# A change to a kernel

A Trainium2 kernel in raw Bass. Each change is traced through the code before it is run; then its result is given, and at the end why.

## The inputs

From the reference program:

~~~python
kernel_name = 'mk_decoder_preln_d2_seqx_r4_6d35db'
~~~

The reference program's inputs, by name, type and shape:

~~~text
x: float32 [16, 256, 256]
ctx_1024: float32 [16, 77, 256]
mask_BxS2_bk1: bool [16, 77]
mask_SxS2_bk1: bool [256, 77]
L0_attn_w_qkv: float32 [256, 768]
L0_attn_b_qkv: float32 [768]
L0_attn_w_out: float32 [256, 256]
L0_attn_b_out: float32 [256]
L0_xattn_Wq: float32 [256, 256]
L0_xattn_bq: float32 [256]
L0_xattn_Wk: float32 [256, 256]
L0_xattn_bk: float32 [256]
L0_xattn_Wv: float32 [256, 256]
L0_xattn_bv: float32 [256]
L0_xattn_Wo: float32 [256, 256]
L0_xattn_bo: float32 [256]
L0_ffn_w1: float32 [8, 256, 512]
L0_ffn_b1: float32 [8, 512]
L0_ffn_w2: float32 [8, 512, 512]
L0_ffn_b2: float32 [8, 512]
L0_ffn_w3: float32 [8, 512, 256]
L0_ffn_b3: float32 [8, 256]
L0_ffn_gate_w: float32 [256, 8]
L0_ffn_gate_b: float32 [8]
L1_attn_Wq: float32 [256, 256]
L1_attn_Wk: float32 [256, 256]
L1_attn_Wv: float32 [256, 256]
L1_attn_Wo: float32 [256, 256]
L1_xattn_Wq: float32 [256, 256]
L1_xattn_bq: float32 [256]
L1_xattn_Wk: float32 [256, 256]
L1_xattn_bk: float32 [256]
L1_xattn_Wv: float32 [256, 256]
L1_xattn_bv: float32 [256]
L1_xattn_Wo: float32 [256, 256]
L1_xattn_bo: float32 [256]
L1_ffn_w_gate: float32 [768, 256]
L1_ffn_w_up: float32 [768, 256]
L1_ffn_w_down: float32 [256, 768]
~~~

## The kernel

This version passes the check below. Parts that the changes do not touch are left out, as marked.

~~~python
import concourse.bass as bass
from concourse import mybir
from contextlib import ExitStack, contextmanager
F32 = mybir.dt.float32
F32R = mybir.dt.float32r
BF16 = mybir.dt.bfloat16
I16 = mybir.dt.int16
U16 = mybir.dt.uint16
U8 = mybir.dt.uint8
I32 = mybir.dt.int32
U32 = mybir.dt.uint32
ALU = mybir.AluOpType
ACT = mybir.ActivationFunctionType
AX = mybir.AxisListType
B, S, D = 16, 256, 256
S2 = 77
S2P = S2 + 1
H = 16
HD = D // H
P = 128
KC = D // P
ST = S // P
TILES = B * ST
EPS = 1e-5
MASKED = -float(2 ** 100)
# ... lines 26 to 32 left out
def semaphores(nc, phase):
    taken = []
    def sem(name):
        taken.append(nc.alloc_semaphore(f"{phase}_{name}"))
# ... lines 37 to 40 left out
def inverse_deviation(nc, pool, ln, par, chain, n, done):
    nc.gpsimd.tensor_tensor(ln["var_eps"][par][:], ln["mv"][par][:, :, 1], ln["eps"][:], ALU.add).then_inc(chain, 1)
    pool.wait_ge(chain, n + 1)
    nc.gpsimd.tensor_tensor(ln["rstd"][par][:], ln["var_eps"][par][:], ln["half"][:], ALU.pow).then_inc(done, 1)
def gate(engine, passed):
    engine.sem_inc(passed, 1)
# ... lines 47 to 66 left out
PAIRS_H = H // 2
NQ = H // 4
MAXW = 72
LEAST_SCORE = -3.0e38
class Layer:
    def __init__(self, kind, w, context, masks, masks_T):
        self.kind, self.w, self.context, self.masks, self.masks_T = kind, w, context, masks, masks_T
        self.cross = kind in ("cross_pad", "cross_mask")
        self.biased = w["bq"] is not None
        self.nk = S2 if self.cross else S
        self.nkc = S2P if self.cross else S
        self.ktiles = 1 if self.cross else ST
        self.krows = S2 if self.cross else P
        self.pairs = GROUP[kind]
        self.groups = PAIRS_H // self.pairs
        if kind == "window":
            w1 = P + R
            self.direct = [(0, 0, w1, 0), (1, S - w1, w1, w1)]
            self.shifted = [(0, 0, w1, 0), (1, S - w1, w1, w1)]
            self.queries = [(0, 2, S - w1, w1, 0)]
        elif kind == "causal":
            self.direct = [(1, 0, S, 0), (0, 0, P, S)]
            self.shifted = [(1, P, P, 0), (0, 0, S, P)]
            self.queries = [(P, 1, 0, P, 0), (0, 1, 0, S, P)]
        else:
            self.direct = [(0, 0, S2P, 0), (1, 0, S2P, S2P)]
            self.shifted = [(0, 0, S, 0)]
            self.queries = [(0, 1, 0, S, 0)]
        self.cut = kind in ("window", "causal")
        self.width1 = sum(n for _, _, n, _ in self.direct)
        self.width2 = sum(n for _, _, n, _ in self.shifted)
R = 32
LOGITS, RANKS = 160, 176
NE, FH = 8, 512
TM = 128
MT = (2 * B * S + NE * (TM - 1)) // TM
# ... lines 103 to 105 left out
class Route:
    def __init__(self, nc, ctx, a, room):
        def sb(name, shape, dt):
            return ctx.enter_context(nc.sbuf_tensor(f"moe_{name}", shape, dt))
# ... lines 110 to 122 left out
        self.rows = [room[:, i * ST * D:(i + 1) * ST * D].rearrange("p (s d) -> p s d", s=ST) for i in range(4)]
        self.rowsT = room[:, 4 * ST * D:4 * ST * D + KC * S].rearrange("p (k t) -> p k t", k=KC)
        self.weight, self.bias = a["L0_ffn_gate_w"], a["L0_ffn_gate_b"]
        self.slots_dram = nc.dram_tensor("moe_slots_dram", [SLOTS, D], F32).ap()
        self.y_dram = nc.dram_tensor("moe_y_dram", [MT * TM, D], F32).ap()
    def spare(self, n):
        return self.slots_dram[NE * REGION + n * TM:NE * REGION + n * TM + TM, :].rearrange("(s p) d -> p s d", p=P)
# ... lines 130 to 136 stand in the diff
    XN_RING = 4 if route else 1
    tag = layers_in[0].kind
    with ExitStack() as ctx:
        def sb(name, shape, dt):
            return ctx.enter_context(nc.sbuf_tensor(f"{tag}_{name}", shape, dt))
        def pb(name, shape):
            return ctx.enter_context(nc.psum_tensor(f"{tag}_{name}", shape, F32))
        sem = ctx.enter_context(semaphores(nc, tag))
# ... lines 145 to 151 left out
        masked = sb("masked", [P, 8, S], BF16)
        m_tok = sb("m_tok", [P, 2, 2, 4, ST], F32)
# ... lines 154 to 162 left out
        if merge:
            got = [sb(f"got{i}", [P, ST, 2, D], F32) for i in range(2)]
            got_pos = [sb(f"got_pos{i}", [P, ST, 2], U32) for i in range(2)]
        if tail or route:
            last_ln = layernorm_tiles(lambda name, shape, dt: sb(f"last_{name}", shape, dt))
            last_xn = [sb("last_xn", [P, ST, D], F32)[:]] if tail else route.rows
# ... lines 169 to 191 left out
        for L in layers_in:
# ... lines 193 to 212 left out
                L.pad_u8 = sb("pad_u8", [P, B, S2], U8)
                L.padT_u8 = sb("padT_u8", [S2, B], U8)
                L.pad_rows = sb("pad_rows", [P, B, S2P], BF16)
                L.padT = sb("padT", [S2, B], F32)
                L.pad_now = [sb(f"pad_now{i}", [P, S2P], BF16) for i in range(2)]
        ps1 = pb("ps1", [P, 2, 512])
# ... lines 219 to 221 left out
        loaded = [sem(f"loaded{i}") for i in range(NL)]
# ... lines 223 to 234 left out
        dve_passed = sem("dve_passed")
# ... lines 236 to 238 left out
        biased = sem("biased")
# ... lines 240 to 243 left out
        pad_ready = sem("pad_ready")
# ... lines 245 to 256 left out
        s1_mm = sem("s1_mm")
        s1_max = sem("s1_max")
# ... lines 259 to 298 left out
        slots_cast = sem("slots_cast")
        noted = sem("noted")
        total_mm = sem("total_mm")
        table = sem("table")
        ends = sem("ends")
        zeroed = sem("zeroed")
        shifted_gates = sem("shifted_gates")
# ... lines 306 to 312 stand in the diff
        bank = lambda k: misc[:, k, :]
        xT_ps = bank(0).rearrange("p (k t) -> p k t", k=KC)
        q_ps = bank(1).rearrange("p (k t) -> p k t", k=KC)
        o_heads = misc[:, :, :].rearrange("p s (h d) -> p (s h) d", d=VW)
        rows_of = (slice(0, 64), slice(64, 128))
        STACK_DMAS = 8
        CTX_COPIES = (CTX_TILES + 1) // 2 * len(crosses)
        ctx_ps = lambda n: (ps2[:, 0, :], ps2[:, 1, :], pso[:, 1, :])[n % 3].rearrange("p (k t) -> p k t", k=KC)
        def k_ps(L):
            return bank(0)[:, 0:KC * L.nk].rearrange("p (k t) -> p k t", k=KC)
        def v_ps(L):
            return bank(1)[:, 0:L.ktiles * D].rearrange("p (k h d) -> p (k h) d", k=L.ktiles, d=HD)
        def steps(engine, step):
            done = 0
            for r in range(NL):
                first, turns = B * r + 4, 5
                if merge and r == 0:
                    turns = 4
                if tail and r == NL - 1:
# ... lines 332 to 344 left out
        def in_merge(ref, lead):
            return bool(merge) and ref + lead < B
        def in_tail(ref, lag):
            return bool(tail or route) and N - B <= ref - lag < N
# ... lines 349 to 354 left out
        def layer_at(ref, lag=0):
            return layers_in[(ref - lag) // B]
        def before(t, ref, lag):
            r = (ref - lag) // B
            return sum(L.groups for L in layers_in[0:r]) * B + (t - lag - r * B) * layers_in[r].groups
        def upto(t, ref, lag, n=1):
# ... lines 361 to 363 left out
        def row_of(i, s):
            return x_sb[:, bass.ds(i * ST + s, 1), :].squeeze(1)
# ... lines 366 to 368 left out
        def x_at(t, ref):
            r = ref // B
            return x_sb[:, bass.ds((t - r * B) * ST, ST), :]
        def item(t, ref):
            return t - (ref // B) * B
        with nc.Block() as block:
            @block.sync
            def _(sp):
                def load_layer(r):
                    L, w = layers_in[r], layers_in[r].w
                    for name, tile in (("wq", L.wq), ("wk", L.wk), ("wv", L.wv), ("wo", L.wo)):
                        sp.dma_start(tile[:], w[name].rearrange("(k p) n -> p k n", p=P)).then_inc(loaded[r], 16)
                        if L.biased and name != "wo":
                            bias = {"wq": L.bq, "wk": L.bk, "wv": L.bv}[name]
                            with nc.allow_non_contiguous_dma(reason="a bias a partition"):
                                sp.dma_start(bias[:], w["b" + name[1]].rearrange("(k p) -> p k", p=P)).then_inc(loaded[r], 16)
                    if L.biased:
                        sp.dma_start(L.bo[:], w["bo"].rearrange("(o n) -> o n", o=1)).then_inc(loaded[r], 16)
                    if L.kind == "cross_mask":
                        sp.dma_start(L.mask_u8[:], L.masks.rearrange("(s p) k -> p s k", p=P)).then_inc(loaded[r], 16)
# ... lines 389 to 396 stand in the diff
                    x_view, _, x_second, x_loaded = load
                    sp.dma_start(x_sb[:, ST:TILES // 4, :], x_view[:, ST:TILES // 4, :]).then_inc(x_second, 16)
                if merge:
                    sp.wait_ge(got_in[0], 64)
                for L in crosses:
                    whole = CTX_TILES - 1
                    sp.dma_start(L.ctx_rows[:, 0:whole, :],
                                 L.context[0:whole * P, :].rearrange("(t p) d -> p t d", p=P)).then_inc(ctx_loaded, 16)
                    sp.dma_start(L.ctx_rows[0:B * S2 - whole * P, whole, :], L.context[whole * P:B * S2, :])\
# ... lines 406 to 408 left out
                if load:
                    for n in range(1, 4):
                        quarter = slice(n * TILES // 4, (n + 1) * TILES // 4)
                        sp.dma_start(x_sb[:, quarter, :], x_view[:, quarter, :]).then_inc(x_loaded, 16)
                if route:
                    with nc.allow_non_contiguous_dma(reason="eight columns"):
                        sp.dma_start(gate_w[:], route.weight.rearrange("(k p) e -> p k e", p=P)).then_inc(route_loaded, 16)
                        sp.dma_start(gate_b[:], route.bias.rearrange("(o e) -> o e", o=1).to_broadcast([P, NE]))\
                          .then_inc(route_loaded, 16)
                def halve_masks():
                    for r, L in enumerate(layers_in):
                        if L.mask_key is None:
                            continue
                        sp.wait_ge(scaled[r], 1)
                        nat = L.mask_nat[-1][:]
                        for part in rows_of:
                            for half in range(2):
                                sp.dma_start(L.mask_key[part, half, :], nat[rows_of[half], :]).then_inc(halved, 16)
                def store(t, ref):
                    e, par = tail_item(t, 4), ref % 2
                    sp.wait_ge(added, t - 3)
                    sp.dma_start(tail.rows_dram[:, bass.ds(e * ST, ST), :], x_sb[:, bass.ds(e * ST, ST), :])\
                      .then_inc(last_stored[par], 16)
                def step(t, ref):
                    par = ref % 2
                    if tail and in_tail(ref, 4):
# ... lines 435 to 443 left out
                    nk = layer_at(ref).nk
                    for hf in range(2):
                        if hf == 0:
                            sp.wait_ge(q_lo, t + 1)
                            sp.wait_ge(q_hi, t + 1)
                        if active(ref, 2):
                            C = layer_at(ref, 2)
                            sp.wait_ge(s2_mm, before(t, ref, 2) + C.groups // 2 * (hf + 1))
                        elif active(ref, 1):
                            sp.wait_ge(s1_mm, layer_at(ref, 1).groups // 2 * hf + 1)
                        pairs = slice(4 * hf, 4 * hf + 4)
                        for n in range(4):
                            rows = slice(n, n + 4 * 31 + 1, 4)
                            sp.dma_start(q_pair[par][rows, pairs, :].bitcast(F32),
                                         q_parts[par][:, n % 2, hf, :].bitcast(F32)).then_inc(stacked[hf], 16)
                        if hf == 0:
                            sp.wait_ge(k_lo, t + 1)
                            sp.wait_ge(k_hi, t + 1)
                        for n in range(4):
                            rows = slice(n, n + 4 * 31 + 1, 4)
                            sp.dma_start(k_pair[par][rows, pairs, 0:nk].bitcast(F32),
                                         k_parts[par][:, n // 2, hf, 0:nk].bitcast(F32)).then_inc(stacked[hf], 16)
                steps(sp, step)
                if route:
                    sp.wait_ge(ends, 1)
                    for e in range(NE):
                        at = sp.value_load(end_row[0:1, e:e + 1], min_val=0, max_val=SLOTS - TM)
                        sp.dma_start(route.slots_dram[bass.ds(at, TM), :].rearrange("(s p) d -> p s d", p=P), route.zeros[:])\
# ... lines 472 to 475 left out
            def _(pool):
                nc.gpsimd.memset(ln["eps"][:], EPS)
                nc.gpsimd.memset(ln["half"][:], -0.5).then_inc(pool_chain, 1)
                for L in layers_in:
                    if not L.biased:
# ... lines 481 to 483 left out
                pool.sem_inc(begun, 1)
                def constants():
                    nc.gpsimd.memset(ones_row[:], 1.0)
                    nc.gpsimd.memset(m_cols[:].bitcast(F32), 0.0)
                    nc.gpsimd.memset(m_rows[:].bitcast(F32), 0.0)
                    for L in layers_in:
# ... lines 490 to 497 stand in the diff
                    op.then_inc(last_chain, 1)
                    pool.wait_ge(last_chain, 1)
                    selected = 0
                    for L in layers_in:
                        if L.kind == "window":
                            w1 = P + R
                            for first, off in ((0, 0), (w1, R)):
                                m = L.mask_nat[0][:, first:first + w1]
                                nc.gpsimd.affine_select(out=m, in_=m, compare_op=ALU.is_ge, fill=MASKED,
# ... lines 507 to 510 left out
                                nc.gpsimd.affine_select(out=m, in_=m, compare_op=ALU.is_ge, fill=MASKED,
# ... lines 512 to 514 left out
                        if L.kind == "causal":
                            for m, sign in zip(L.mask_nat, (1,)):
                                nc.gpsimd.affine_select(out=m[:, P:3 * P], in_=m[:, P:3 * P], compare_op=ALU.is_ge, fill=MASKED,
# ... lines 518 to 544 left out
                def add_bias(t, ref):
# ... lines 546 to 548 left out
                    gate(pool, pool_passed)
                    row = in_x(t, ref)
                    for s in range(ST):
                        op = nc.gpsimd.tensor_tensor(row(t, s), row(t, s), L.out_bias[:], ALU.add)
                    op.then_inc(biased, 1)
                def gather(t, ref):
# ... lines 555 to 558 left out
                    nc.gpsimd.tensor_copy(got_pos[par][:], merge.pos[:, bass.ds(t * ST, ST), :]).then_inc(got_at, 1)
# ... lines 560 to 567 left out
                def scatter(t, ref):
# ... lines 569 to 572 left out
                    nc.gpsimd.tensor_copy(route.slot[:, bass.ds(e * ST, ST), :], slot_f[:]).then_inc(slots_cast, 1)
                    pool.wait_ge(rank_mm, e + 1)
                    nc.gpsimd.tensor_tensor(route.filled[:], route.filled[:], both[par][:, 0], ALU.add).then_inc(count_one, 1)
                    pool.wait_ge(count_one, e + 1)
                    nc.gpsimd.tensor_tensor(route.filled[:], route.filled[:], both[par][:, 1], ALU.add).then_inc(counted, 1)
# ... lines 578 to 584 left out
                def note(t, ref):
# ... lines 586 to 589 left out
                    nc.gpsimd.tensor_copy(route.best[:, bass.ds(e * ST, ST), :], best8[:, :, 0:2]).then_inc(noted, 1)
                def cut(t, ref, qd):
# ... lines 592 to 594 left out
                    pool.wait_ge(expd, before(t, ref, 2) + 2 * qd + 2)
                    gate(pool, pool_passed)
                    if L.kind == "window":
# ... lines 598 to 604 left out
                        gate(pool, pool_passed)
# ... lines 606 to 616 left out
                def step(t, ref):
                    par = ref % 2
                    if active(ref, 0):
                        L = layer_at(ref)
                        if L.cross:
# ... lines 622 to 624 left out
                            if ref >= 2:
                                pool.wait_ge(v_mm, t - 1)
                                gate(pool, pool_passed)
                            nc.gpsimd.tensor_copy(L.ctx_b[par][:], L.ctxT[:, :, bass.ds(item(t, ref) * S2, S2)])\
                              .then_inc(ctx_ready, 1)
                    for i in range(PAIRS_H):
                        if i % 2 and active(ref, 2) and layer_at(ref, 2).cut:
                            cut(t, ref, i // 2)
                        if i == (4 if ref == 0 else 1) and active(ref, 0) and layer_at(ref).biased:
# ... lines 634 to 638 left out
                        if i == 4 and in_tail(ref, 4):
                            e = tail_item(t, 4)
                            pool.wait_ge(last_stat, e + 1)
                            if tail:
                                inverse_deviation(nc, pool, last_ln, 0, last_chain, e + 1, last_scaled)
                            else:
                                wait(pool, last_normed, e)
                                inverse_deviation(nc, pool, last_ln, 0, last_chain, e * 2 + 1, last_chain)
                                pool.wait_ge(last_chain, e * 2 + 3)
                                nc.gpsimd.tensor_tensor(minus_mean[:], last_ln["mv"][0][:, :, 0], last_ln["rstd"][0][:], ALU.mult)\
                                  .then_inc(mean_scaled, 1)
                                pool.wait_ge(mean_scaled, e + 1)
                                nc.gpsimd.tensor_tensor(minus_mean[:], minus_mean[:], minus_one[:], ALU.mult)\
                                  .then_inc(last_scaled, 1)
# ... lines 653 to 661 stand in the diff
                    if active(ref, 0):
                        pool.wait_ge(v_ev, t + 1)
                        if active(ref, 2):
                            pool.wait_ge(pv_mm, (t - 1) * NQ)
                        gate(pool, pool_passed)
                        kr, kt = L.krows, L.ktiles
                        nc.gpsimd.tensor_copy(v_aug[par][0:kr, 0:kt].rearrange("p k h d -> p (k h) d")[:, :, 0:HD],
# ... lines 669 to 671 left out
                if merge:
# ... lines 673 to 678 left out
                if merge:
# ... lines 680 to 687 left out
            def _(dve):
                def scale_layer(r):
                    L = layers_in[r]
                    dve.wait_ge(loaded[r], 16 * n_load[r])
                    op = nc.vector.tensor_scalar(L.wq[:], L.wq[:], HD ** -0.5, None, ALU.mult)
                    if L.biased:
                        op = nc.vector.tensor_scalar(L.bq[:], L.bq[:], HD ** -0.5, None, ALU.mult)
                    if L.kind == "cross_mask":
                        nc.vector.tensor_scalar(L.mask_nat[0][:].rearrange("p (s k) -> p s k", s=ST)[:, :, 0:S2],
# ... lines 697 to 705 stand in the diff
                    L = layers_in[r]
                    if L.biased:
                        n = with_bias.index(L)
                        if n:
                            dve.wait_ge(bias_mm, n)
                        nc.vector.tensor_copy(bv_wide[:], L.bv[:].unsqueeze(2).to_broadcast([P, KC, P])).then_inc(widened, 1)
                        dve.wait_ge(bias_mm, n + 1)
                        nc.vector.tensor_copy(L.out_bias[:], pso[:, r, 0:D]).then_inc(bias_done, 1)
                def low_part(parts, psum, bias, high, done, t, nk):
                    dve.wait_ge(high, t + 1)
                    for k in range(KC):
                        op = nc.vector.scalar_tensor_tensor(parts[:, 1, k, 0:nk], psum[:, k, :], bias[:, k:k + 1],
                                                            parts[:, 0, k, 0:nk].bitcast(F32), ALU.add, ALU.subtract)
                    op.then_inc(done, 1)
                def split_max(t, ref, lag, hf):
                    i = t - lag
                    n = i * 2 + hf
                    L = layer_at(ref, lag)
                    dve.wait_ge(s1_max, before(t, ref, lag) + L.groups // 2 * (hf + 1))
                    if ref - lag >= 1:
                        dve.wait_ge(m_mm, n - 1)
                    cols = m_cols[:, hf].rearrange("p s c -> p c s")
                    for ab in range(2):
                        op = nc.vector.tensor_copy(cols[:, 64 * ab:64 * ab + 4, :], m_tok[:, hf, ab])
                    op.then_inc(m_hi, 1)
                    dve.wait_ge(m_hi, n + 1)
                    for ab in range(2):
                        op = nc.vector.tensor_tensor(cols[:, 64 * ab + 4:64 * ab + 8, :], m_tok[:, hf, ab],
                                                     cols[:, 64 * ab:64 * ab + 4, :].bitcast(F32), ALU.subtract)
                    op.then_inc(m_lo, 1)
                def row_max(t, ref, i):
                    L = layer_at(ref, 1)
                    if i % L.pairs:
# ... lines 739 to 760 stand in the diff
                    dve.wait_ge(proj_mm, d + 1)
                    if layer_at(ref, lag).biased:
                        dve.wait_ge(biased, biased_upto(d, ref - lag))
                    x = x_at(d, ref - lag)
                    nc.vector.tensor_tensor(x, x, bank(1).rearrange("p (s n) -> p s n", s=ST), ALU.add).then_inc(added, 1)
                def biased_upto(d, dref):
                    r = dref // B
                    return d + 1 - B * sum(not L.biased for L in layers_in[0:r])
# ... lines 769 to 771 left out
                def find_best(t, ref):
# ... lines 773 to 775 left out
                    gate_step(e, 1, nc.vector.tensor_tensor(gates[:], seen_at[:, 0], gate_b[:].unsqueeze(1).to_broadcast([P, ST, NE]),
                                                            ALU.add))
# ... lines 778 to 783 left out
                def choose(t, ref):
# ... lines 785 to 788 left out
                    gate_step(e, 5, nc.vector.tensor_tensor(hot[par][:].rearrange("p s k e -> p (s k) e"),
                                                            iota_e[:].unsqueeze(1).to_broadcast([P, ST * 2, NE]),
                                                            best_f[:].rearrange("p s k -> p (s k)").unsqueeze(2)
                                                            .to_broadcast([P, ST * 2, NE]), ALU.is_equal))
                    nc.vector.tensor_tensor(both[par][:], hot[par][:, :, 0], hot[par][:, :, 1], ALU.add).then_inc(chosen, 1)
                def place(t, ref):
# ... lines 795 to 797 left out
                    nc.vector.tensor_tensor(hot[par][:], hot[par][:], seen_at[:, 1].unsqueeze(2).to_broadcast([P, ST, 2, NE]),
                                            ALU.mult).then_inc(slot_chain, 1)
                    dve.wait_ge(slot_chain, e + 1)
                    nc.vector.reduce_sum(slot_f[:].rearrange("p s k -> p (s k)"), hot[par][:].rearrange("p s k e -> p (s k) e"), AX.X)\
                      .then_inc(placed, 1)
                def tile_table():
# ... lines 804 to 811 left out
                    te, row = (room[:, 2 * MT * NE + n * MT:2 * MT * NE + n * MT + MT] for n in range(2))
                    by_tile = lambda m: m[:].unsqueeze(1).to_broadcast([P, MT, NE])
                    total = bank(1)[:, 0:NE]
                    dve.wait_ge(total_mm, 1)
                    nc.vector.tensor_copy(end_row[:], total).then_inc(ends, 1)
# ... lines 817 to 839 left out
                def merge_rows(t, ref, n):
# ... lines 841 to 847 left out
                    row = row_of(t, s)
# ... lines 849 to 851 left out
                def stats(t, ref):
# ... lines 853 to 857 left out
                    if load and ref in (0, 1, 4):
                        dve.wait_ge(load[{0: 1, 1: 2, 4: 3}[ref]], 48 if ref == 4 else 16)
                    statistics(nc, dve, ln, ref % 2, in_x(t, ref), bn, dve_passed, stat, t)
                def step(t, ref):
# ... lines 862 to 869 left out
                    for i in range(PAIRS_H):
                        if i == 6 and active(ref, 3):
                            dve.wait_ge(o_mm, t - 2)
                            nc.vector.reciprocal(recip[:].unsqueeze(2), o_heads[:, :, HD:HD + 1]).then_inc(recip_done, 1)
# ... lines 874 to 948 left out
            def _(act):
# ... lines 950 to 954 left out
                def max_rows(t, lag, hf):
                    act.wait_ge(m_mm, (t - lag) * 2 + hf + 1)
                    nc.scalar.activation(m_rows[0:MAXW, hf, :], bank(0)[0:MAXW, 0:S], ACT.Copy).then_inc(m_ev, 1)
                def exponentials(t, ref, i):
# ... lines 959 to 963 left out
                    act.wait_ge(s2_mm, before(t, ref, 2) + i // L.pairs + 1)
# ... lines 965 to 1030 left out
                def step(t, ref):
# ... lines 1032 to 1039 left out
                    for i in range(PAIRS_H):
# ... lines 1041 to 1071 left out
                        if i == 1 and active(ref, 0):
                            L = layer_at(ref)
                            if active(ref, 2):
                                for hf in range(2):
                                    act.wait_ge(stacked[hf], (t - 1) * 16 * STACK_DMAS)
# ... lines 1077 to 1081 left out
                        if i == 2 and active(ref, 0):
                            L = layer_at(ref)
                            high_part(k_parts[par], k_ps(L), L.bk, k_mm, k_hi, t, L.nk)
# ... lines 1085 to 1096 left out
            def _(pe):
                def turn_context():
                    n = 0
                    for L in crosses:
                        pe.wait_ge(ctx_loaded, 32 * len(crosses))
                        for first in range(0, CTX_TILES, 2):
                            if n >= 3:
                                pe.wait_ge(ctx_copied, n - 2)
                            for t in (first, first + 1):
                                cols = min(P, B * S2 - t * P)
                                for k in range(KC):
                                    op = nc.tensor.transpose(ctx_ps(n)[:, k, (t - first) * P:(t - first) * P + cols],
                                                             L.ctx_rows[0:cols, t, k * P:k * P + P], ident[0:cols, 0:cols])
                            op.then_inc(ctx_turned, 1)
                            n += 1
                def bias_product(r):
                    L = layers_in[r]
                    if L.biased:
# ... lines 1115 to 1119 left out
                            nc.tensor.matmul(pso[:, r, 0:D], bv_wide[:, k, :], L.wo[:, k, :], start=(k == 0), stop=False)
                        nc.tensor.matmul(pso[:, r, 0:D], ones_row[:], L.bo[:], start=False, stop=True).then_inc(bias_mm, 1)
                def scores(t, ref, i):
                    L = layer_at(ref, 1)
                    if i % L.pairs:
                        return
                    par = (ref - 1) % 2
# ... lines 1127 to 1149 stand in the diff
                    if i % L.pairs:
                        return
                    par, hf, kr = ref % 2, i // 4, L.krows
                    if i % 4 == 0:
                        pe.wait_ge(m_ev, (t - 2) * 2 + hf + 1)
                    wait(pe, expd, before(t, ref, 2) + i // L.pairs)
                    fresh = True
                    if L.mask_key is not None:
                        for half in range(2):
                            for ab in range(2):
                                dst = ps2[0:kr, ab, 0:2 * S].rearrange("p (j t) -> p j t", j=2)
                                m = L.mask_key[rows_of[ab], half, :].unsqueeze(1).to_broadcast([64, 2, S])
                                nc.tensor.matmul(dst, eye[rows_of[ab], half, 0:kr], m, start=(half == 0), stop=False,
                                                 skip_group_check=True)
                        fresh = False
                    for j in range(L.pairs):
                        for n, (q0, tiles, hop, nq, col) in enumerate(L.queries):
                            for ab in range(2):
                                dst = ps2[0:kr, ab, j * L.width2 + col:j * L.width2 + col + tiles * nq]
                                m = m_rows[rows_of[ab], hf, q0:q0 + nq].unsqueeze(1)
                                if tiles == 2:
                                    m = bass.AP(m.tensor, m.offset, [list(m.ap[0]), [hop, 2], [1, nq]])
                                nc.tensor.matmul(dst.rearrange("p (s t) -> p s t", s=tiles), selects[rows_of[ab], i % 4 + j, 0:kr],
                                                 m, start=(fresh and j == 0 and n == 0), stop=False, skip_group_check=True)
                    for j in range(L.pairs):
                        for kt, q0, nq, col in L.shifted:
                            for ab in range(2):
                                op = nc.tensor.matmul(ps2[0:kr, ab, j * L.width2 + col:j * L.width2 + col + nq],
                                                      k_pair[par][rows_of[ab], i + j, kt * P:kt * P + kr],
                                                      q_pair[par][rows_of[ab], i + j, q0:q0 + nq],
                                                      start=False, stop=True, skip_group_check=True)
                    op.then_inc(s2_mm, 1)
                def pv(t, ref, lag, qd):
# ... lines 1183 to 1186 left out
                    else:
                        pe.wait_ge(expd, before(t, ref, lag) + (qd + 1) * (2 // L.pairs))
# ... lines 1189 to 1193 left out
                    for m, (kt, q0, nq, col) in enumerate(order):
                        for j in range(4):
                            dst = pso[32 * j:32 * j + 32, qd // 2, (qd % 2) * S:(qd % 2) * S + S]
                            op = nc.tensor.matmul(dst[:, q0:q0 + nq], v_aug[par][0:kr, kt, 4 * qd + j, :],
                                                  prob[0:kr, qd % 2, j // 2, j % 2, col:col + nq],
                                                  start=(m == 0), stop=(m == len(order) - 1), skip_group_check=True)
# ... lines 1200 to 1217 left out
                def ranks(t, ref):
# ... lines 1219 to 1223 left out
                    nc.tensor.matmul(out, row_before[:], both[par][:].rearrange("p s e -> p (s e)"), start=True, stop=False,
                                     skip_group_check=True)
                    nc.tensor.matmul(out.rearrange("p (s e) -> p s e", e=NE), route.ones[:],
                                     route.filled[:].unsqueeze(1).to_broadcast([P, ST, NE]), start=False, stop=False,
                                     skip_group_check=True)
                    nc.tensor.matmul(out[:, NE:2 * NE], ones_b[:], both[par][:, 0], start=False, stop=True,
                                     skip_group_check=True).then_inc(rank_mm, 1)
                def max_out(t, lag, hf):
                    pe.wait_ge(m_lo, (t - lag) * 2 + hf + 1)
# ... lines 1233 to 1375 left out
TS = TM // P
RING = 4
# ... lines 1378 to 1386 left out
def experts(nc, a, ident, ffn, route):
    with ExitStack() as ctx:
        def sb(name, shape, dt):
            return ctx.enter_context(nc.sbuf_tensor(f"moe_{name}", shape, dt))
        sem = ctx.enter_context(semaphores(nc, "moe"))
# ... lines 1392 to 1394 left out
        with ExitStack() as inner:
            def isb(name, shape, dt):
                return inner.enter_context(nc.sbuf_tensor(f"moe_{name}", shape, dt))
            def ipb(name, banks):
                return inner.enter_context(nc.psum_tensor(f"moe_{name}", [P, banks, 512], F32))
            weights = [isb(f"weights{i}", [P, WPACK], F32) for i in range(RING)]
            rows = [isb(f"rows{i}", [P, TS, D], F32) for i in range(RING)]
# ... lines 1402 to 1410 left out
            turned, copied, l1, act1, l2, act2, l3, y_done = (
# ... lines 1412 to 1436 left out
            with nc.Block() as block:
                @block.sync
                def _(sp):
                    def tile(j, r, uses):
# ... lines 1441 to 1446 left out
                        sp.dma_start(weights[r][:], a["moe_w"][bass.ds(e, 1)].squeeze(0)).then_inc(w_in[r], 16)
# ... lines 1448 to 1455 left out
                def _(pool):
# ... lines 1457 to 1464 left out
                def _(pe):
                    def turn_rows(j, r, uses):
# ... lines 1467 to 1471 left out
                        op.then_inc(turned, 1)
# ... lines 1473 to 1481 left out
                    def tile(j, r, uses):
                        _, w2, w3, _, _, _ = views(weights[r])
# ... lines 1484 to 1514 left out
                def _(act):
# ... lines 1516 to 1531 left out
                def _(dve):
                    def columns(j):
                        dve.wait_ge(turned, j + 1)
                        nc.vector.tensor_copy(rowsT[:].rearrange("p k t -> p (k t)"), turned_ps[:, 0, 0:KC * TM]).then_inc(copied, 1)
                    def tile(j, r, uses):
# ... lines 1537 to 1544 left out
                        nc.vector.tensor_tensor(y[r][:], y_ps[:, r % YR, 0:TS * D].rearrange("p (s d) -> p s d", s=TS),
                                                b3.unsqueeze(1).to_broadcast([P, TS, D]), ALU.add).then_inc(y_done, 1)
# ... lines 1547 to 1575 left out
                    def rescale(m):
                        nc.vector.tensor_tensor(blocks(m), blocks(m), each(wscale, m), ALU.mult).then_inc(raw_quant, 1)
# ... lines 1578 to 1592 left out
FI = 768
# ... lines 1594 to 1604 left out
class FfnWeights:
    def __init__(self, nc, ctx):
        self.turned = ctx.enter_context(nc.sbuf_tensor("ffn_weights", [P, 3, FI // P * D], F32))
        self.gate = self.turned[:, 0, :].rearrange("p (k f) -> p k f", k=KC)
# ... lines 1609 to 1622 left out
def quantised_ffn(nc, x_sb, ident, weights, x_peak, x_dram, out_dram):
    with ExitStack() as ctx:
        def sb(name, shape, dt):
            return ctx.enter_context(nc.sbuf_tensor(f"ffn_{name}", shape, dt))
        sem = ctx.enter_context(semaphores(nc, "ffn"))
# ... lines 1628 to 1697 left out
        with nc.Block() as block:
            @block.sync
            def _(sp):
# ... lines 1701 to 1709 left out
            def _(pool):
# ... lines 1711 to 1724 left out
            def _(dve):
# ... lines 1726 to 1730 left out
                def across(stage, n):
                    dve.wait_ge(turned_top[stage], 1)
                    link(nc.vector.reduce_max(row_top[0:n, stage:stage + 1], turned_ps[0:n, 0:P], AX.X))
                    nc.vector.tensor_scalar(spread[0:n, stage, 0:n], ident[0:n, 0:n], row_top[0:n, stage:stage + 1], None,
                                            ALU.mult).then_inc(spread_top[stage], 1)
# ... lines 1736 to 1743 left out
                nc.vector.reduce_max(top[:, X_:X_ + 1], x_peak[:], AX.X).then_inc(found[0], 1)
# ... lines 1745 to 1750 left out
                for c in range(NCH):
# ... lines 1752 to 1754 left out
                    nc.vector.tensor_scalar(x_chunk(c), x_chunk(c), -ROUND, QMAX, ALU.add, ALU.min).then_inc(x_ready, 1)
# ... lines 1756 to 1759 left out
                nc.vector.reduce_max(top[:, GATE:GATE + 1], peak[:, 0, :], AX.X).then_inc(found[1], 1)
# ... lines 1761 to 1773 left out
                for n in range(NG):
# ... lines 1775 to 1778 left out
                    nc.vector.tensor_tensor(group(n), gate_q[n % 2][:], sig_q[n % 2][:], ALU.mult).then_inc(gated, 1)
# ... lines 1780 to 1782 left out
                nc.vector.reduce_max(top[:, UP:UP + 1], peak[:, 1, :], AX.X).then_inc(found[2], 1)
# ... lines 1784 to 1794 left out
                for n in range(NG):
                    dve.wait_ge(gated_q, n + 1)
                    dve.wait_ge(up_ready, n + 1)
                    nc.vector.tensor_tensor(group(n), gate_q[n % 2][:], up_q[n % 2], ALU.mult).then_inc(multiplied, 1)
# ... lines 1799 to 1801 left out
                nc.vector.reduce_max(top[:, PROD:PROD + 1], peak[:, 3, :], AX.X).then_inc(found[3], 1)
# ... lines 1803 to 1805 left out
                def quantise(b):
                    cols = slice(b * S, b * S + S)
                    nc.vector.tensor_scalar(wide[:, :, cols], wide[:, :, cols], inverse[:, PROD:PROD + 1], ROUND,
                                            ALU.mult, ALU.add).then_inc(rounded, 1)
# ... lines 1810 to 1829 left out
            def _(act):
# ... lines 1831 to 1866 left out
            def _(pe):
# ... lines 1868 to 1875 left out
                def across(stage, first, n):
                    pe.wait_ge(found[stage], 1)
                    nc.tensor.transpose(turned_ps[0:n, 0:P], top[:, first:first + n], ident[:]).then_inc(turned_top[stage], 1)
# ... lines 1879 to 1883 left out
                for n in range(NG):
# ... lines 1885 to 1888 left out
                    products(weights.gate, n, n % RING_PS).then_inc(gate_mm, 1)
# ... lines 1890 to 1922 left out
def program(nc, a, out):
    with ExitStack() as top:
        ident = top.enter_context(nc.sbuf_tensor("ident", [P, P], F32))
        setup = top.enter_context(nc.semaphore("setup"))
# ... lines 1927 to 1929 left out
        with nc.Block() as block:
            @block.gpsimd
            def _(pool):
                nc.gpsimd.memset(ident[:], 0.0).then_inc(setup, 1)
                pool.wait_ge(setup, 1)
                nc.gpsimd.affine_select(out=ident[:], in_=ident[:], compare_op=ALU.not_equal, fill=1.0, base=0,
                                        pattern=[[-1, P]], channel_multiplier=1).then_inc(setup, 1)
        x_sb = top.enter_context(nc.sbuf_tensor("x_sb", [P, TILES, D], F32))
        x_peak = top.enter_context(nc.sbuf_tensor("x_peak", [P, B], F32))
        ffn = FfnWeights(nc, top)
        layers(nc, a, ident, x_sb, x_flat, ffn, Tail(x_dram.rearrange("(t p) d -> p t d", p=P), x_peak))
        quantised_ffn(nc, x_sb, ident, ffn, x_peak, x_dram, out_flat)
def layers(nc, a, ident, x_sb, x_flat, ffn, tail):
    with ExitStack() as ctx:
        route = Route(nc, ctx, a, ffn.turned)
        x_first, x_second, x_loaded = (ctx.enter_context(nc.semaphore(n)) for n in ("x_first", "x_second", "x_loaded"))
        q_pair = [ctx.enter_context(nc.sbuf_tensor(f"q_pair{i}", [P, PAIRS_H, S], F32R)) for i in range(2)]
# ... lines 1947 to 1955 stand in the diff
        with nc.Block() as block:
            @block.sync
            def _(sp):
                sp.dma_start(x_sb[:, 0:ST, :], x_view[:, 0:ST, :]).then_inc(x_first, 16)
            @block.gpsimd
            def _(pool):
                for i in range(2):
                    nc.gpsimd.memset(v_aug[i][:], 0.0)
                nc.gpsimd.memset(eye[:], 0.0).then_inc(filled, 1)
                pool.wait_ge(filled, 1)
                for i in range(2):
                    op = nc.gpsimd.memset(v_aug[i][:, :, :, HD:HD + 1], 1.0)
                op.then_inc(filled, 1)
            @block.vector
            def _(dve):
                dve.wait_ge(filled, 1)
                for half in range(2):
# ... lines 1973 to 1986 stand in the diff
                w = {"wq": a["L0_attn_w_qkv"][:, 0:D], "wk": a["L0_attn_w_qkv"][:, D:2 * D],
                     "wv": a["L0_attn_w_qkv"][:, 2 * D:3 * D], "wo": a["L0_attn_w_out"],
                     "bq": a["L0_attn_b_qkv"][0:D], "bk": a["L0_attn_b_qkv"][D:2 * D],
                     "bv": a["L0_attn_b_qkv"][2 * D:3 * D], "bo": a["L0_attn_b_out"]}
                return Layer(kind, w, None, None, None)
            of, mask = {"cross_pad": ("L0_xattn", "mask_BxS2_bk1"), "causal": ("L1_attn", None),
                        "cross_mask": ("L1_xattn", "mask_SxS2_bk1")}[kind]
            w = {k: a.get(f"{of}_{n}") for k, n in names.items()}
# ... lines 1995 to 2001 stand in the diff
def score_order(w):
    lead = w.shape[:-1]
    return w.reshape(*lead, KC, 2, 4, HD).swapaxes(-1, -2).reshape(*lead, D)
def value_order(w):
    tail = w.shape[1:]
    return w.reshape(2, 2, 2, 2, HD, *tail).swapaxes(1, 2).reshape(D, *tail)
def pack(inputs):
    import numpy as np
    a = {n: np.asarray(v) for n, v in inputs.items()}
    rows = lambda w: w.reshape(NE, w.shape[1] // P, P, w.shape[2]).transpose(0, 2, 1, 3).reshape(NE, P, -1)
    cols = lambda b: b.reshape(NE, FB, P).transpose(0, 2, 1)
    a["moe_w"] = np.concatenate(
        [rows(a.pop("L0_ffn_w1")), rows(a.pop("L0_ffn_w2")), rows(a.pop("L0_ffn_w3")), cols(a.pop("L0_ffn_b1")),
# ... lines 2015 to 2024 left out
    for of, biased in (("L0_xattn", True), ("L1_attn", False), ("L1_xattn", True)):
        for n in ("Wq", "Wk") + (("bq", "bk") if biased else ()):
            a[f"{of}_{n}"] = score_order(a[f"{of}_{n}"])
        a[f"{of}_Wv"] = value_order(a[f"{of}_Wv"].T).T
        a[f"{of}_Wo"] = value_order(a[f"{of}_Wo"])
        if biased:
# ... lines 2031 to 2035 left out
def kernel(**inputs):
# ... lines 2037 to 2041 left out
    arguments = {n: nc.dram_tensor(f"{n}_in", v.shape, mybir.dt.from_np(v.dtype), kind="ExternalInput").ap()
                 for n, v in arrays.items()}
    out = nc.dram_tensor("x_out", _SHAPE, F32, kind="ExternalOutput").ap()
# ... lines 2045 to 2047 left out
~~~

## The check

Each version is built for the chip and then run in the instruction-level simulator with its race detector on. The run must end, and the outputs must be finite and agree with the reference within bounds. A version can fail by a data race, a semaphore race, a deadlock, NaN or inf, wrong values, a read of memory that it has not written, or a refusal by the build. The simulator fills memory that was never written with NaN and refuses most reads of bytes that still belong to an earlier tile.

## Change 1, to the kernel above

~~~diff
--- before.py
+++ after.py
@@ -130,7 +130,7 @@
 class Tail:
     def __init__(self, rows_dram, peak):
         self.rows_dram, self.peak = rows_dram, peak
-def attention(nc, layers_in, x_sb, q_pair, k_pair, v_aug, ident, selects, to_all, eye, merge=None, tail=None, route=None, load=None):
+def attention(nc, layers_in, x_sb, q_pair, k_pair, v_aug, ident, selects, eye, merge=None, tail=None, route=None, load=None):
     NL = len(layers_in)
     N = NL * B
     STEPS = N + (7 if route else 5 if tail else 3)
@@ -306,7 +306,7 @@
         gate_exp = sem("gate_exp")
         sent = [sem(f"sent{i}") for i in range(XN_RING)]
         last_stored = [sem(f"last_stored{i}") for i in range(2)]
-        n_load = [4 + (4 if L.biased else 0) + {"cross_mask": 2, "cross_pad": 3}.get(L.kind, 0) for L in layers_in]
+        n_load = [4 + (4 if L.biased else 0) + {"cross_mask": 2, "cross_pad": 2}.get(L.kind, 0) for L in layers_in]
         n_half = sum({"cross_mask": 4}.get(L.kind, 0) for L in layers_in)
         crosses = [L for L in layers_in if L.cross]
         with_bias = [L for L in layers_in if L.biased]
@@ -389,8 +389,8 @@
                         sp.dma_start(L.maskT_u8[:], L.masks_T).then_inc(loaded[r], 16)
                     if L.kind == "cross_pad":
                         flat = L.masks.rearrange("b k -> (b k)").rearrange("(o n) -> o n", o=1)
-                        for row in (0, 64):
-                            sp.dma_start(L.pad_u8[row:row + 1].rearrange("p b k -> p (b k)"), flat).then_inc(loaded[r], 16)
+                        sp.dma_start(L.pad_u8[:].rearrange("p b k -> p (b k)"), flat.to_broadcast([P, B * S2]))\
+                          .then_inc(loaded[r], 16)
                         sp.dma_start(L.padT_u8[:], L.masks_T).then_inc(loaded[r], 16)
                 load_layer(0)
                 if load:
@@ -490,8 +490,6 @@
                         if L.mask_nat is not None:
                             for m in L.mask_nat:
                                 nc.gpsimd.memset(m[:], 0.0)
-                        if L.kind == "cross_pad":
-                            nc.gpsimd.memset(L.pad_rows[:], 0.0)
                     if tail or route:
                         nc.gpsimd.memset(last_ln["eps"][:], EPS)
                     op = nc.gpsimd.memset(last_ln["half"][:], -0.5)
@@ -653,9 +651,9 @@
                     if active(ref, 0) and layer_at(ref).kind == "cross_pad":
                         L = layer_at(ref)
                         if active(ref, 2):
-                            pool.wait_ge(s1_mm, before(t, ref, 1))
+                            pool.wait_ge(s1_max, before(t, ref, 1))
                         gate(pool, pool_passed)
-                        nc.gpsimd.tensor_copy(L.pad_now[par][:], L.pad_rows[:, bass.ds(item(t, ref), 1), :].squeeze(1))\
+                        nc.gpsimd.tensor_copy(L.pad_now[par][:, 0:S2], L.pad_rows[:, bass.ds(item(t, ref), 1), 0:S2].squeeze(1))\
                           .then_inc(pad_ready, 1)
                     if routing(ref, 7):
                         scatter(t, ref)
@@ -697,9 +695,7 @@
                                                 L.mask_u8[:], -1.0, -MASKED, ALU.add, ALU.mult)
                         op = nc.vector.tensor_scalar(L.mask_nat[1][0:S2, :], L.maskT_u8[:], -1.0, -MASKED, ALU.add, ALU.mult)
                     if L.kind == "cross_pad":
-                        for row in (0, 64):
-                            nc.vector.tensor_scalar(L.pad_rows[row:row + 1, :, 0:S2], L.pad_u8[row:row + 1],
-                                                    -1.0, -MASKED, ALU.add, ALU.mult)
+                        nc.vector.tensor_scalar(L.pad_rows[:, :, 0:S2], L.pad_u8[:], -1.0, -MASKED, ALU.add, ALU.mult)
                         op = nc.vector.tensor_scalar(L.padT[:], L.padT_u8[:], -1.0, -MASKED, ALU.add, ALU.mult)
                     op.then_inc(scaled[r], 1)
                 def widen(r):
@@ -739,22 +735,20 @@
                         return
                     hf, j = i // 4, i % 4
                     dve.wait_ge(s1_mm, before(t, ref, 1) + i // L.pairs + 1)
-                    if L.mask_nat is not None:
-                        gate(dve, dve_passed)
-                        junk = 0
-                        for p in range(L.pairs):
-                            for qt, _, nk, col in L.direct:
-                                for ab in range(2):
-                                    nk_real = min(nk, L.nk)
-                                    op = nc.vector.tensor_tensor_reduce(
-                                        masked[:, junk, 0:nk_real], ps1[:, ab, p * L.width1 + col:p * L.width1 + col + nk_real],
-                                        L.mask_nat[0][:, col:col + nk_real], 1.0, LEAST_SCORE, ALU.add, ALU.max,
-                                        m_tok[:, hf, ab, j + p, qt:qt + 1])
-                                    junk += 1
-                    else:
-                        op = nc.vector.reduce_max(
-                            m_tok[:, hf, :, j:j + 2, :].rearrange("p a j s -> p a (j s)"),
-                            ps1[:, :, 0:2 * L.width1].rearrange("p a (j k) -> p a j k", j=2 * ST)[:, :, :, 0:S2], AX.X)
+                    padded = L.kind == "cross_pad"
+                    if padded and i == 0:
+                        dve.wait_ge(pad_ready, item(t - 1, ref - 1) + 1)
+                    gate(dve, dve_passed)
+                    junk = 0
+                    for p in range(L.pairs):
+                        for qt, _, nk, col in L.direct:
+                            for ab in range(2):
+                                nk_real = min(nk, L.nk)
+                                mask = L.pad_now[(ref - 1) % 2][:, 0:nk_real] if padded else L.mask_nat[0][:, col:col + nk_real]
+                                op = nc.vector.tensor_tensor_reduce(
+                                    masked[:, junk, 0:nk_real], ps1[:, ab, p * L.width1 + col:p * L.width1 + col + nk_real],
+                                    mask, 1.0, LEAST_SCORE, ALU.add, ALU.max, m_tok[:, hf, ab, j + p, qt:qt + 1])
+                                junk += 1
                     op.then_inc(s1_max, 1)
                 def add_output(t, ref, lag):
                     d = t - lag
@@ -1127,23 +1121,13 @@
                     if i % 4 == 0:
                         pe.wait_ge(stacked[i // 4], t * 16 * STACK_DMAS)
                     wait(pe, s1_max, before(t, ref, 1) + i // L.pairs)
-                    fresh = True
-                    if L.kind == "cross_pad":
-                        if i == 0:
-                            pe.wait_ge(pad_ready, item(t - 1, ref - 1) + 1)
-                        for ab in range(2):
-                            rows = L.pad_now[par][rows_of[ab], :].unsqueeze(1).to_broadcast([64, L.pairs * ST, S2P])
-                            nc.tensor.matmul(ps1[:, ab, 0:L.pairs * L.width1].rearrange("p (j k) -> p j k", k=S2P),
-                                             to_all[rows_of[ab], :], rows, start=True, stop=False,
-                                             skip_group_check=True)
-                        fresh = False
                     for j in range(L.pairs):
                         for qt, k0, nk, col in L.direct:
                             for ab in range(2):
                                 op = nc.tensor.matmul(ps1[:, ab, j * L.width1 + col:j * L.width1 + col + nk],
                                                       q_pair[par][rows_of[ab], i + j, qt * P:qt * P + P],
                                                       k_pair[par][rows_of[ab], i + j, k0:k0 + nk],
-                                                      start=fresh, stop=True, skip_group_check=True)
+                                                      start=True, stop=True, skip_group_check=True)
                     op.then_inc(s1_mm, 1)
                 def shifted(t, ref, i):
                     L = layer_at(ref, 2)
@@ -1947,9 +1931,8 @@
         k_pair = [ctx.enter_context(nc.sbuf_tensor(f"k_pair{i}", [P, PAIRS_H, S], F32R)) for i in range(2)]
         v_aug = [ctx.enter_context(nc.sbuf_tensor(f"v_aug{i}", [P, ST, H, VW], F32)) for i in range(2)]
         selects = ctx.enter_context(nc.sbuf_tensor("selects", [P, 4, P], F32R))
-        to_all = ctx.enter_context(nc.sbuf_tensor("to_all", [P, P], BF16))
         eye = ctx.enter_context(nc.sbuf_tensor("eye", [P, 2, P], BF16))
-        picked = ctx.enter_context(nc.sbuf_tensor("picked", [P, 5], F32))
+        picked = ctx.enter_context(nc.sbuf_tensor("picked", [P, 4], F32))
         picked2 = ctx.enter_context(nc.sbuf_tensor("picked2", [P, 4], F32))
         filled, turned = (ctx.enter_context(nc.semaphore(n)) for n in ("filled", "picked_done"))
         x_view = x_flat.rearrange("(t p) d -> p t d", p=P)
@@ -1973,14 +1956,12 @@
                     for part in (slice(0, 64), slice(64, 128)):
                         nc.vector.tensor_copy(eye[part, half, 64 * half:64 * half + 64], ident[part, part])
                 nc.vector.tensor_tensor(picked[:, 0:4], ident[:, 0:4], ident[:, 4:8], ALU.add)
-                nc.vector.tensor_tensor(picked2[:], ident[:, 64:68], ident[:, 68:72], ALU.add)
-                nc.vector.tensor_tensor(picked[:, 4:5], ident[:, 0:1], ident[:, 64:65], ALU.add).then_inc(turned, 1)
+                nc.vector.tensor_tensor(picked2[:], ident[:, 64:68], ident[:, 68:72], ALU.add).then_inc(turned, 1)
                 dve.wait_ge(turned, 1)
                 nc.vector.tensor_tensor(picked[:, 0:4], picked[:, 0:4], picked2[:], ALU.add).then_inc(turned, 1)
                 dve.wait_ge(turned, 2)
-                nc.vector.tensor_scalar(selects[:, 0:4, :], picked[:, 0:4].unsqueeze(2).to_broadcast([P, 4, P]),
-                                        -1.0, None, ALU.mult)
-                nc.vector.tensor_copy(to_all[:], picked[:, 4:5].to_broadcast([P, P])).then_inc(turned, 1)
+                nc.vector.tensor_scalar(selects[:], picked[:].unsqueeze(2).to_broadcast([P, 4, P]),
+                                        -1.0, None, ALU.mult).then_inc(turned, 1)
         names = {"wq": "Wq", "wk": "Wk", "wv": "Wv", "wo": "Wo", "bq": "bq", "bk": "bk", "bv": "bv", "bo": "bo"}
         def layer(kind):
             if kind == "window":
@@ -1995,7 +1976,7 @@
             context = a["ctx_1024"].rearrange("b s d -> (b s) d") if mask else None
             return Layer(kind, w, context, a[mask] if mask else None, a[f"{mask}_T"] if mask else None)
         def attend(*kinds, **ends):
-            attention(nc, [layer(k) for k in kinds], x_sb, q_pair, k_pair, v_aug, ident, selects, to_all, eye, **ends)
+            attention(nc, [layer(k) for k in kinds], x_sb, q_pair, k_pair, v_aug, ident, selects, eye, **ends)
         attend("window", "cross_pad", route=route, load=(x_view, x_first, x_second, x_loaded))
         experts(nc, a, ident, ffn, route)
         attend("causal", "cross_mask", merge=route, tail=tail)
~~~

### Trace

**Step 1. The hunks in order.**
- `attention` loses the parameter `to_all`.
- `n_load` for cross_pad goes from 3 extra DMAs to 2.
- `pad_u8`: two one-row DMAs (partitions 0 and 64) become one broadcast to 128 partitions.
- The Pool `memset` of `pad_rows` goes.
- Pool's `pad_now` copy covers columns 0:77, and its guard changes from `s1_mm` to `s1_max`.
- DVE `scale_layer` writes all partitions of `pad_rows[:, :, 0:S2]`.
- `row_max`: cross_pad leaves `reduce_max` for `tensor_tensor_reduce` with `pad_now`; DVE waits on `pad_ready` and runs `gate`.
- `scores`: the mask matmul into `ps1` and PE's `pad_ready` wait go; every `start` is True.
- `layers`: `to_all` goes, `picked` shrinks to 4 columns, and the increments of `turned` move.
- The call in `attend` matches the new signature.

**Step 2. Names and load count.** Is `to_all` still used? The definition, the `tensor_copy`, the matmul operand, the parameter and the argument are all removed; the signature and call now have the same nine positional arguments. For the biased cross_pad layer, the printed load lines give 4 weights, 3 biases, `bo`, `pad_u8` and `padT_u8`: 10 DMAs, 160 counts. `n_load` is 4+4+2 = 10, and `dve.wait_ge(loaded[r], 16 * n_load[r])` waits for 160. No early pass and no unreachable value.

**Step 3. The broadcast DMA.** `flat` is [1, 1232]; the destination `[P, B*S2]` is 128 x 1232 uint8 with contiguous rows, and dim 0 steps one partition. The source repeats, and the Trainium skill's DMA page allows repeats in a source while it forbids them in a destination. The last dim is contiguous, so there is one run per partition, far below the descriptor limit. All 128 partitions of `pad_u8` are written before DVE reads them.

**Step 4. Setup of `selects`.** The first `turned` increment now sits on the `picked2` add, preceded on DVE by the `picked[:, 0:4]` add. Can the later add read a stale `picked`? The VectorE page says a next operation follows the pipeline flush, but that a same-engine read-after-write needs a semaphore or one intervening DVE operation. For `picked`, the `picked2` add intervenes and the wait on 1 follows it; `picked2` carries the increment itself. The second add increments to 2, waited before `selects[:]` is built. [P,4] broadcast to [P,4,128] matches `selects`. The final total stays 3, so an unseen wait on that total would still be met.

**Step 5. Bytes of `pad_rows` and `pad_now`.** Without the memset, column 77 of `pad_rows` is never written. Who reads it? The Pool copy takes `0:S2`, columns 0..76, and writes `pad_now[par][:, 0:S2]`. `row_max` reads `0:nk_real`, with `nk_real = min(78, 77) = 77`. The only 78-wide reader was the removed matmul. The unwritten column has no printed reader left. Rows other than 0 and 64, formerly zero, now hold the mask through `pad_rows[:, :, 0:S2]`. DVE no longer follows a Pool write of this tile, so that ordering need is gone. The wait from Pool to `scaled[1]` may be in the omitted lines 622 to 624; it cannot be quoted, and the copy needed it in the old form too.

**Step 6. `pad_now` read after write.** The cross_pad layer is layer 1, so its items have ref 16..31. Item 16 is copied at Pool step 16 into `pad_now[0]`, making `pad_ready` 1. At DVE step 17, `(ref-1)%2` = 0, and for i == 0 the wait is `item(16,16)+1` = 1. Item 20 goes into slot 0 with `pad_ready` 5; DVE step 21 waits for 5. Item 31 goes into slot 1 and DVE step 32 waits for 16, the total of 16 copies. Later groups of an item follow the first on the same DVE queue. `pad_ready` is incremented only by these copies.

**Step 7. `pad_now` write after read.** Pool step 18 overwrites slot 0, read by DVE for item 16. `before(18, 18, 1)` is 16 window items' groups plus (18-1-16)=1 cross item's groups, which is everything through item 16. `s1_max` is incremented by the last reduce of a group, so reaching that value means DVE finished item 16. The old `s1_mm` would not have covered DVE; the new one does. At step 16 the count covers window items through 14 and is harmless.

**Step 8. Could that wait close a cycle?** Pool step 18 needs DVE's step-17 maxima; those need `pad_ready` 1 from Pool step 16 and `s1_mm` from PE step 17. DVE step 17 was already indirectly behind that copy, because PE waited for it before raising `s1_mm`. The visible Pool work after this point, the `v_aug` copy, waits for `v_ev` at t+1, a later event than the new one. PE no longer waits for the pad copy directly in `scores`. No edge runs from DVE step 17 to Pool's end of step 18 in the printed lines.

**Step 9. Waits removed with the PE block.** `pad_ready` also implied that Pool's `v_aug` copy of the item before had been issued earlier. Did `pv` lean on it? Its waits are partly in lines 1183 to 1193, left out. Window items run the same `pv` with no `pad_ready` at all, but that alone does not settle it for cross_pad items. `q_pair` and `k_pair` remain behind `stacked`, and `ps1` behind `s1_max`.

**Step 10. PSUM content.** Each `direct` entry is one K=64 matmul into its own columns: 0:78 and 78:156 for a head, then 156:312 for the second. Setting `start` clears the bank's bits, not its data, as the PSUM page states. Nothing accumulates afterward, so repeated starts lose nothing. The `ab` halves use different banks. Column 77 comes from old `k_pair` data left by the window layer, whose `nk` is 256, and is skipped by `nk_real`.

**Step 11. The new DVE operands.** `masked[:, junk, 0:77]` is SBUF bf16, one input is PSUM and the other SBUF bf16, so there is one PSUM tensor input. The old `j:j+2` and `2 * L.width1` indicate 2 pairs: junk runs 2·2·2 = 8, indices 0..7 of `masked`'s 8. Output `m_tok[:, hf, ab, j+p, qt]` matches the old order a, j, s: column base p·156 + 78·qt. All 128 token partitions need the same key mask, which the broadcast supplies.

**Step 12. Values.** (u8 − 1)·2^100 gives 0 or −2^100, exact in bf16. Score plus mask, maximum from −3e38, equals the former masked maximum, including rows wholly masked. The second pass's key mask `padT` is untouched, so numerator and maximum stay consistent. `gate(dve, dve_passed)` is a bare increment after the waits, already used for other kinds. Space shrinks by about 260 bytes a partition.

**Step 13. Weighing.** No certain or possible fault emerged. The riskiest new access is DVE's read of `pad_now`; `dve.wait_ge(pad_ready, ...)` closes its start and `pool.wait_ge(s1_max, before(t, ref, 1))` closes its reuse. The unseen waits leave a small remainder. The forecast is a pass.

Verdict before the run: it passes the check (chance of passing: 91 in 100).

### Result

The version passed the check. It also gave the right result on a Trainium2 chip.

## Why change 1 passed

A near version read memory that it had not written, or went out of bounds:

~~~text
RuntimeError: Attempt to read data for sbuf tensor window_pad_rows (id: 123) accessed memory that's partially uninitialized
~~~

From that version to this one:

~~~diff
--- before.py
+++ after.py
@@ -654,5 +654,5 @@
                             pool.wait_ge(s1_max, before(t, ref, 1))
                         gate(pool, pool_passed)
-                        nc.gpsimd.tensor_copy(L.pad_now[par][:], L.pad_rows[:, bass.ds(item(t, ref), 1), :].squeeze(1))\
+                        nc.gpsimd.tensor_copy(L.pad_now[par][:, 0:S2], L.pad_rows[:, bass.ds(item(t, ref), 1), 0:S2].squeeze(1))\
                           .then_inc(pad_ready, 1)
                     if routing(ref, 7):
~~~

The weak spot is column 77 of `pad_rows`. The tile is `[P, B, S2P]`, 78 columns a row. The deleted Pool `memset` used to fill all 78, while DVE writes only `L.pad_rows[:, :, 0:S2]`, 77 columns. Every remaining printed reader must therefore stop at 77.

The Pool copy does: it reads `L.pad_rows[:, bass.ds(item(t, ref), 1), 0:S2]` into `L.pad_now[par][:, 0:S2]`. `row_max` does too, since `nk_real` is min(78, 77) = 77.

The near version differs only in that copy. It took `:` on both sides, so each copy also read the unwritten column 77, and the message names `window_pad_rows` as partially uninitialized. In the kernel before the change the same full-width copy was safe, because `nc.gpsimd.memset(L.pad_rows[:], 0.0)` protected it. The deciding rule, that memory must be written before it is read, comes from the stated check and the message.

The new reader is ordered on both sides. `dve.wait_ge(pad_ready, item(t - 1, ref - 1) + 1)` puts the read after its copy. `pool.wait_ge(s1_max, before(t, ref, 1))` puts slot reuse after the DVE reads.

The trace in hindsight. Step 5 decided it, by following column 77 from the missing `memset` to the 77-wide reads; steps 6 and 7 closed the ordering.

One statement in step 5 is false: "The only 78-wide reader was the removed matmul". The earlier Pool copy read 78 columns of `pad_rows` as well, and it is the read the near version kept. The matmul read 78 columns of `pad_now`.

The unseen waits touched in steps 4, 5, 8 and 9, and the pair count that step 11 inferred because `GROUP` is not printed, gave no fault in the simulator run. The correct chip result adds that its values came out right there; it does not show each wait separately.

To carry over. When a change removes a memset of a padded tile, compare the columns still written with the width of every remaining reader, plain copies included. When the consumer moves to another engine, check that the buffer's reuse wait counts that engine's progress.
